# A change to a kernel

A Trainium2 kernel in raw Bass. Each change is traced through the code before it is run; then its result is given, and at the end why.

## The inputs

From the reference program:

~~~python
kernel_name = 'mk_gnn_ffn_d1_gnn_r8_6fe119'
~~~

The reference program's inputs, by name, type and shape:

~~~text
x: float32 [6250, 256]
src: int32 [200000]
dst: int32 [200000]
edge_attr_2: float32 [200000, 2]
L0_gnn_W_forward: float32 [64, 256]
L0_gnn_W_reverse: float32 [64, 256]
L0_gnn_attn_forward: float32 [1, 4, 64]
L0_ffn_gate_w: float32 [256, 16]
L0_ffn_gate_b: float32 [16]
L0_ffn_w1: float32 [16, 256, 512]
L0_ffn_b1: float32 [16, 512]
L0_ffn_w2: float32 [16, 512, 256]
L0_ffn_b2: float32 [16, 256]
L0_ffn_gamma: float32 [256]
L0_ffn_beta: float32 [256]
~~~

## The kernel

This version passes the check below. Parts that the changes do not touch are left out, as marked.

~~~python
from contextlib import ExitStack
import concourse.bass as bass
from concourse import mybir
F32 = mybir.dt.float32
BF16 = mybir.dt.bfloat16
I32 = mybir.dt.int32
U32 = mybir.dt.uint32
ALU = mybir.AluOpType
ACT = mybir.ActivationFunctionType
AX = mybir.AxisListType
ds = bass.ds
P = 128
# ... lines 13 to 27 left out
EDGES = 200000
K = 16
CHUNK = K * P
RING = 2
EARLY = 1
EARLY_SETS = 8
NCH = -(-EDGES // (CHUNK * RING)) * RING
NIT = NCH // RING
# ... lines 36 to 41 left out
K_LAST = -(-(EDGES - (NCH - 1) * CHUNK) // P)
EXTRA = 8192
assert UPC * HEADS * W <= 512 and K_LAST > EARLY_SETS and EARLY < RING
# ... lines 45 to 70 left out
def after(eng, sem, count):
    if isinstance(count, int) and count <= 0:
        return
    eng.wait_ge(sem, count)
# ... lines 75 to 96 left out
def build(nc, x, src, dst, attr, w_fwd, w_rev, w_fwd_t, w_rev_t, attn_t, gate_w, gate_b,
          w1, b1, w2, b2, gamma, beta, out):
    table = nc.dram_tensor("node_table", (NP, ROW), F32).ap()
    dispatched = nc.dram_tensor("dispatched", (SLOTS, XROW), F32).ap()
    expert_rows = nc.dram_tensor("expert_rows", (2 * NP, D), F32).ap()
    with ExitStack() as whole:
        def tensors(ctx):
            def sb(name, shape, dt=F32):
                return ctx.enter_context(nc.sbuf_tensor(name, shape, dt))
            def ps(name, shape, dt=F32):
                return ctx.enter_context(nc.psum_tensor(name, shape, dt))
            def sem(name):
                return ctx.enter_context(nc.semaphore(name))
            return sb, ps, sem
        sb, _, sem = tensors(whole)
        ident = sb("ident", [P, P])
        ones = sb("ones", [P, P])
        eps = sb("eps", [P, 1])
        iota_w = sb("iota_w", [P, W])
        token_rows = sb("token_rows", [P, NT, D])
        expert_f = sb("expert_f", [P, NJ])
        expert_of_tile = sb("expert_of_tile", [1, NJ], I32)
        row_of_tile = sb("row_of_tile", [1, NJ], I32)
        more_turns = sb("more_turns", [1, 1], I32)
        run_end = sb("run_end", [1, E], I32)
        pad_row = sb("pad_row", [P, XROW])
        sent = [sem("rows_sent0"), sem("rows_sent1")]
        shared = sb("shared", [P, max(HEADS * (NP + W), E * FC * D + R5 * KC * F + E * FC + D + E * D)])
        w2_sb = shared[:, 0:E * FC * D].rearrange("p (e c d) -> p e c d", e=E, c=FC)
        tail = E * FC * D + R5 * KC * F
        b1_sb = shared[:, tail:tail + E * FC]
        beta_sb = shared[:, tail + E * FC:tail + E * FC + D]
        b2_at = tail + E * FC + D
        b2_sb = shared[:, b2_at:b2_at + E * D].rearrange("p (e d) -> p e d", e=E)
        w2_loaded = sem("second_weights_loaded")
        s_b1 = sem("biases_loaded")
        s_beta = sem("beta_loaded")
        s_x = [sem(f"x_loaded{v}") for v in range(4)]
        routed = sem("tiles_routed")
        padded = sem("padding_written")
        returned = sem("expert_rows_complete")
        block = whole.enter_context(nc.Block(no_gpsimd_drain=True))
        with ExitStack() as graph:
            gsb, _, _ = tensors(graph)
            acc = shared[0:MSG, 0:HEADS * (NP + W)].rearrange("p (h n) -> p h n", h=HEADS)
            run_max = gsb("run_max", [P, K, HEADS])
            neg_shift = gsb("neg_shift", [P, 1])
            gate_w_sb = gsb("gate_w_sb", [P, KC, E])
            gate_b_sb = gsb("gate_b_sb", [P, E])
            earlier = gsb("earlier", [P, P], BF16)
            ones_b = gsb("ones_b", [P, P], BF16)
            iota_e = gsb("iota_e", [P, E])
            pad_expert = gsb("pad_expert", [P, 1])
            pad_far = gsb("pad_far", [P, 1])
            stage_edges(nc, tensors, locals())
            slots_ready = sem("slots_ready")
            constants = sem("constants3")
            run_known = sem("run_ends_ready")
            with ExitStack() as nodes:
                node_sb, _, _ = tensors(nodes)
                xs = node_sb("xs", [P, R5, XROW])
                stage_nodes(nc, tensors, locals())
                stage_experts(nc, tensors, locals())
def stage_edges(nc, tensors, g):
    block = g["block"]
    x, src, dst, attr, table, dispatched = (g[n] for n in ("x", "src", "dst", "attr", "table", "dispatched"))
    ident, ones, eps, iota_w, token_rows, acc, run_max, neg_shift = (
        g[n] for n in ("ident", "ones", "eps", "iota_w", "token_rows", "acc", "run_max", "neg_shift"))
    with ExitStack() as edges:
        esb, _, esem = tensors(edges)
        attr_all = esb("attr_all", [P, 2, NCH * K])
        dst_rel = esb("dst_rel", [P, NCH * K])
        firsts = esb("firsts", [1, NU], I32)
        extras = esb("extras", [1, NCH], I32)
        before = esb("before", [1, NCH], I32)
        behind = esb("behind", [P, NU])
        s_x = g["s_x"]
        index = esb("index", [P, RING, K], I32)
        rows = esb("rows", [P, RING, K, ROW])
        chunk_at = 4 * MOST * ROW - EARLY * K * ROW
        assert EARLY_SETS * ROW <= chunk_at and chunk_at + 5 * NCH <= (RING - EARLY) * K * ROW
        index_ready = [esem(f"index_ready{s}") for s in range(RING)]
        gathered = [esem(f"gathered{s}") for s in range(RING)]
        prepared = esem("edges_prepared")
        def gather(pool, s, ks, done):
            for k in ks:
                pool.indirect_dma_start(out=rows[:, s, k, :], out_offset=None, in_=table,
                                        in_offset=bass.IndirectOffsetOnAxis(ap=index[:, s, k:k + 1], axis=0))\
                    .then_inc(done, 16)
        with ExitStack() as ctx:
            sb, ps, sem = tensors(ctx)
            dst_i = dst_rel[:, :].bitcast(I32)
            attn_sb = sb("attn_sb", [HD, HEADS])
            w_all = sb("w_all", [P, KC, ROW])
            stats = sb("stats", [P, 2, MOST, 6])
            mv = sb("mv", [P, 3, MOST, 2])
            rstd = sb("rstd", [P, 4, MOST])
            lohi = sb("lohi", [P, 2, NU])
            x_tr = sb("x_tr", [P, 3 * 2 * D])[:, :]\
                .rearrange("p (v w c n) -> p v w c n", v=3, w=2, c=KC)
            tab = rows[:, :, :, :].rearrange("p s k r -> p (s k r)")[:, 0:4 * MOST * ROW]\
                .rearrange("p (v u r) -> p v u r", v=4, u=MOST)
            spare = attr_all[:, :, :].rearrange("p d c -> p (d c)")
            w_nat = spare[0:HD, 0:2 * D].rearrange("p (d n) -> p d n", d=2)
            tab_max = sb("tab_max", [P, 2, HEADS])
            ten = sb("ten", [P, 10])
            ten_max = sb("ten_max", [10, 1])
            lohi_c = sb("lohi_c", [P, 2, 7])
            row = [lohi[0:1, 0, :], lohi[0:1, 1, :], behind[0:1, :]]
            chunk = rows[:, EARLY:RING, :, :].rearrange("p s k r -> p (s k r)")[0:1, chunk_at:chunk_at + 5 * NCH]\
                .rearrange("p (m c) -> p m c", m=5)
            span = before
            small = sb("small", [1, 16])
            p_xt = ps("p_xt", [P, 3, 512])
            p_tab = ps("p_tab", [P, 3, 512])
            p_a = ps("p_a", [P, 512])
            p_b = ps("p_b", [P, 512])
            p_c = p_xt[:, 2, :]
            p_d = p_tab[:, 2, :]
            s_edge = sem("destinations_loaded")
            s_attr = sem("edge_weights_loaded")
            s_w = sem("weights_loaded")
            s_ident = sem("ident_ready")
            s_chain = sem("dve_steps")
            s_eps = sem("eps_ready")
            s_bn = sem("stats_ready")
            s_mv = sem("mean_var_ready")
            s_sd = sem("deviation_ready")
            s_rstd = sem("rstd_ready")
            s_xt = sem("x_transposed")
            s_xtc = sem("x_t_copied")
            s_tab = sem("table_tile_done")
            s_tabc = [sem("table_tiles_copied_act"), sem("table_tiles_copied_dve")]
            s_max = sem("table_max_taken")
            s_stored = [sem(f"table_stored{v}") for v in range(4)]
            s_wp = sem("weight_steps_pe")
            s_wd = sem("weight_steps_dve")
            s_mp = sem("ranges_and_maxima_moved")
            s_lohi = sem("range_steps")
            s_ten = sem("maxima_columns")
            s_tenc = sem("maxima_reduced")
            s_shift = sem("shift_value")
            s_init = sem("pool_steps")
            part_of = [max(i for i in range(NPART) if PARTS[i] <= t) for t in range(NT)]
            pairs = -(-NT // 2)
            triples = -(-NT // TRIPLE)
            def pair(q):
                return range(2 * q, min(2 * q + 2, NT))
            def triple(j):
                return range(TRIPLE * j, min(TRIPLE * j + TRIPLE, NT))
            def by_act(j):
                return j % 3 == 2
            def copied(n):
                return (s_tabc[0], n // 3), (s_tabc[1], n - n // 3)
            def copied_part(i):
                return copied(-(-PARTS[i + 1] // TRIPLE))
            def rows_of(dram, i):
                a, b = PARTS[i], PARTS[i + 1]
                return dram[a * P:b * P, :].rearrange("(u p) d -> p u d", p=P)
            @block.sync
            def _(sp):
                def load(i):
                    sp.dma_start(token_rows[:, PARTS[i]:PARTS[i + 1], 0:D], rows_of(x, i)).then_inc(s_x[i % 4], 16)
                for d, (nat, tr) in enumerate(((g["w_fwd"], g["w_fwd_t"]), (g["w_rev"], g["w_rev_t"]))):
                    sp.dma_start(w_nat[:, d, :], nat).then_inc(s_w, 16)
                    sp.dma_start(w_all[:, :, d * COLS:d * COLS + HD],
                                 tr.rearrange("(c p) f -> p c f", p=P)).then_inc(s_w, 16)
                sp.dma_start(attn_sb[:, :], g["attn_t"]).then_inc(s_w, 16)
                for i in range(NPART):
                    after(sp, s_x[i % 4], 16 * (i // 4))
                    load(i)
                sp.dma_start(dst_i[:, :], dst).then_inc(s_edge, 16)
                for s in range(RING):
                    sp.dma_start(index[:, s, :], src[s]).then_inc(index_ready[s], 16)
                sp.wait_ge(s_wp, 1)
                sp.dma_start(attr_all[:, :, :], attr).then_inc(s_attr, 16)
                for i in range(NPART):
                    for copies, n in copied_part(i):
                        sp.wait_ge(copies, n)
                    sp.dma_start(rows_of(table, i), tab[:, i % 4, 0:PARTS[i + 1] - PARTS[i], :])\
                      .then_inc(s_stored[i % 4], 16)
            @block.gpsimd
            def _(pool):
                pool.memset(ident[:, :], 0.0).then_inc(s_init, 1)
                pool.wait_ge(s_init, 1)
                pool.affine_select(out=ident[:, :], in_=ident[:, :], compare_op=ALU.not_equal, fill=1.0,
                                   base=0, pattern=[[-1, P]], channel_multiplier=1).then_inc(s_ident, 1)
                pool.memset(ones[:, :], 1.0).then_inc(s_ident, 1)
                pool.iota(iota_w[:, :], pattern=[[1, W]], base=0, channel_multiplier=0,
                          allow_small_or_imprecise_dtypes=True).then_inc(s_ident, 1)
                pool.memset(acc[:, 1:HEADS, :], 0.0).then_inc(s_init, 1)
                for v in range(4):
                    pool.wait_ge(s_stored[v], 16 * ((NPART + 3 - v) // 4))
                pool.wait_ge(s_max, 2 * NPART)
                for s in range(EARLY + 1):
                    pool.wait_ge(index_ready[s], 16)
                    gather(pool, s, range(K if s < EARLY else EARLY_SETS), gathered[s])
            @block.scalar
            def _(act):
                def copy(q):
                    n = len(pair(q))
                    act.wait_ge(s_xt, q + 1)
                    if q >= 3:
                        act.wait_ge(s_tab, (2 * q - 5) // TRIPLE + 1)
                    act.activation(x_tr[:, q % 3, 0:n, :, :].rearrange("p w c n -> p (w c n)"),
                                   p_xt[:, q % 3, 0:n * D], ACT.Copy).then_inc(s_xtc, 1)
                def table_copy(j):
                    i = part_of[TRIPLE * j]
                    act.wait_ge(s_tab, j + 1)
                    act.wait_ge(s_rstd, i + 1)
                    if i >= 4:
                        act.wait_ge(s_stored[i % 4], 16 * (i // 4))
                        act.wait_ge(s_max, 2 * (i - 3))
                    for t in triple(j):
                        u = t - PARTS[i]
                        m = t % TRIPLE
                        last = act.activation(tab[:, i % 4, u, :], p_tab[:, j % 3, m * ROW:(m + 1) * ROW], ACT.Copy,
                                              scale=rstd[:, i % 4, u:u + 1])
                    last.then_inc(s_tabc[0], 1)
                def deviation(i):
                    n = PARTS[i + 1] - PARTS[i]
                    act.wait_ge(s_mv, i + 1)
                    if i >= 4:
                        for copies, m in copied_part(i - 4):
                            act.wait_ge(copies, m)
                    act.activation(rstd[:, i % 4, 0:n], mv[:, i % 3, 0:n, 1], ACT.Sqrt, bias=eps[:, 0:1])\
                       .then_inc(s_sd, 1)
                act.wait_ge(s_eps, 1)
                act.activation(ten_max[:, :], eps[0:10, :], ACT.Sqrt, bias=eps[0:10, 0:1])
                deviated, given = 0, 2
                for q in range(pairs):
                    copy(q)
                    if q < 2:
                        deviation(q)
                        deviated = q + 1
                    while given < triples and -(-(TRIPLE * given + 1) // 2) + 2 <= q:
                        table_copy(given)
                        given += 3
                    if q >= 2 and deviated < NPART and 2 * q >= PARTS[deviated - 1]:
                        deviation(deviated)
                        deviated += 1
                while deviated < NPART:
                    deviation(deviated)
                    deviated += 1
                while given < triples:
                    table_copy(given)
                    given += 3
            @block.tensor
            def _(pe):
                pe.wait_ge(s_ident, 1)
                for _ in range(16):
                    pe.transpose(p_tab[:, 2, 0:P], ident[:, :], ident[:, :])
                pe.wait_ge(s_w, 5 * 16)
                for d in range(2):
                    for c in range(KC):
                        last = pe.matmul(p_a[:, (2 * d + c) * HEADS:(2 * d + c + 1) * HEADS],
                                         w_nat[:, d, c * P:(c + 1) * P], attn_sb[:, :], start=True, stop=True)
                last.then_inc(s_wp, 1)
                def transpose(q):
                    after(pe, s_xtc, q - 2)
                    for t in pair(q):
                        pe.wait_ge(s_x[part_of[t] % 4], 16 * (part_of[t] // 4 + 1))
                        for c in range(KC):
                            at = (t % 2) * D + c * P
                            last = pe.transpose(p_xt[:, q % 3, at:at + P], token_rows[:, t, c * P:(c + 1) * P],
                                                ident[:, :])
                    last.then_inc(s_xt, 1)
                def product(t):
                    q, j, m = t // 2, t // TRIPLE, t % TRIPLE
                    pe.wait_ge(s_xtc, q + 1)
                    if t == 0:
                        pe.wait_ge(s_wd, 2)
                    if m == 0 and j >= 3:
                        copies, n = copied(j - 2)[0 if by_act(j) else 1]
                        pe.wait_ge(copies, n)
                    for c in range(KC):
                        last = pe.matmul(p_tab[:, j % 3, m * ROW:(m + 1) * ROW], x_tr[:, q % 3, t % 2, c, :],
                                         w_all[:, c, :], start=(c == 0), stop=(c == KC - 1))
                    if t == triple(j)[-1]:
                        last.then_inc(s_tab, 1)
# ... lines 377 to 419 left out
            def _(dve):
                done = [0]
                def link(ins):
                    done[0] += 1
                    ins.then_inc(s_chain, 1)
                    dve.wait_ge(s_chain, done[0])
# ... lines 426 to 536 left out
                link(dve.tensor_tensor(most, most, base, ALU.subtract))
                link(dve.tensor_copy(span[:, :], most))
                link(dve.tensor_single_scalar(span[:, :], span[:, :], WSH, ALU.logical_shift_right))
                link(dve.tensor_copy(count, span[:, :]))
                link(dve.scalar_tensor_tensor(out=count, in0=count, scalar=1.0, in1=widest, op0=ALU.add,
                                              op1=ALU.mult))
                link(dve.memset(most, 1.0))
                link(dve.tensor_tensor_scan(until, most, count, 0.0, ALU.mult, ALU.add))
                link(dve.tensor_tensor(until, until, count, ALU.subtract))
                dve.tensor_copy(before[:, :], until)
                link(dve.scalar_tensor_tensor(out=count, in0=count, scalar=float(EXTRA), in1=base, op0=ALU.mult,
                                              op1=ALU.add))
                dve.tensor_copy(extras[:, :], count)
                dve.wait_ge(s_mp, 5)
                for h, (lo_b, behind_b) in enumerate(((p_a, p_c), (p_b, p_tab[:, 1, :]))):
                    half = slice(h * (NU // 2), (h + 1) * (NU // 2))
                    dve.tensor_tensor(by_unit[:, half, :], by_unit[:, half, :],
                                      lo_b[:, 0:NU // 2].unsqueeze(2).broadcast_to([P, NU // 2, KU]),
                                      ALU.subtract)
                    dve.tensor_copy(behind[:, half], behind_b[:, 0:NU // 2])
                dve.wait_ge(s_mp, 4)
                link(dve.tensor_copy(small[:, 10:16], p_d[0:1, P + 4:P + 10]))
                link(dve.tensor_scalar(small[:, 0:4], p_d[0:1, P:P + 4], small[:, 14:15], None, ALU.mult))
                link(dve.scalar_tensor_tensor(out=small[:, 4:8], in0=small[:, 10:14], scalar=small[:, 15:16],
                                              in1=small[:, 0:4], op0=ALU.mult, op1=ALU.add))
                link(dve.tensor_reduce(small[:, 8:9], small[:, 4:8], AX.X, ALU.max))
                dve.tensor_scalar(small[:, 9:10], small[:, 8:9], -1.0, HEADROOM, ALU.mult, ALU.add)\
                   .then_inc(s_shift, 1)
                dve.wait_ge(s_mp, 6)
                dve.wait_ge(s_init, 2)
                dve.tensor_copy(neg_shift[:, :], p_d[:, 2 * P:2 * P + 1]).then_inc(prepared, 1)
        with ExitStack() as ctx:
            sb, ps, sem = tensors(ctx)
            msg = sb("msg", [P, K, MSG])
            hot = sb("hot", [P, K, W])
            hot_ex = sb("hot_ex", [P, K, HEADS, W])
            raw = sb("raw", [P, K, HEADS])
            score = sb("score", [P, 2, K, HEADS])
            rel_x = sb("rel_x", [P, K])
            iota_x = sb("iota_x", [P, W])
            p_part = ps("p_part", [P, K, HD])
            p_win = ps("p_win", [P, 512])
            p_extra = ps("p_extra", [P, 512])
            p_x = p_extra[:, 0:HEADS * W]
            p_dve = ps("p_dve", [P, 512])
            p_attr = ps("p_attr", [P, 512])
            p_ex = ps("p_ex", [P, 512])
            iota_p = p_dve[:, 0:W]
            rev_p = p_dve[:, W:W + K * HEADS].rearrange("p (k h) -> p k h", k=K)
            attr_p = p_attr[:, 0:2 * K].rearrange("p (d k) -> p d k", d=2)
            ex_p = p_ex[:, 0:K * HEADS].rearrange("p (k h) -> p k h", k=K)
            turns = sem("pool_turns")
            rev_score = sem("reverse_scores_ready")
            attr_ready = sem("edge_weights_ready")
            rev_part = sem("reverse_part_ready")
            fwd_part = sem("forward_part_ready")
            raw_ready = sem("raw_scores_ready")
            msg_ready = sem("messages_ready")
            hot_ready = sem("hot_ready")
            max_taken = sem("max_taken")
            score_ready = sem("score_ready")
            exp_ready = sem("exp_ready")
            val_ready = sem("weighted_hot_ready")
            summed = sem("window_summed")
            added = sem("window_added")
            x_hot = sem("extra_hot_ready")
            x_summed = sem("extra_window_summed")
            s_iota = sem("iota_in_psum")
            def chunks(eng, begin, step, begun=0):
                loaded = begin(0)
                for s in range(begun, RING):
                    step(s, s, 0, loaded)
                with eng.Fori(1, NIT - 2) as it:
                    loaded = begin(it)
                    for s in range(RING):
                        step(it * RING + s, s, it, loaded)
                for it in range(NIT - 2, NIT):
                    loaded = begin(it)
                    for s in range(RING):
                        step(it * RING + s, s, it, loaded)
            def final(c):
                return isinstance(c, int) and c == NCH - 1
            def arrived(c, it):
                return 16 * (K * it + (K_LAST if final(c) else K))
            def load(eng, ap, most):
                return nc.values_load_multi_w_load_instructions(
                    ap, engines=[eng.engine], min_val=0, max_val=most)[1]
            def load_own(eng, ap, most):
                return nc.values_load_multi_w_load_instructions(
                    ap, engines=[eng.engine], min_val=0, max_val=most,
                    skip_runtime_bounds_check_because="made on the chip from node numbers below N")[1]
            def sum_units(pe, psum, weighted, units):
                per = K // units
                for k in range(K):
                    u = k // per
                    last = pe.matmul(psum[0:MSG, u * HEADS * W:(u + 1) * HEADS * W], msg[:, k, :],
                                     weighted[:, k, :, :].rearrange("p h w -> p (h w)"),
                                     start=(k % per == 0), stop=(k % per == per - 1))
                return last
            @block.sync
            def _(sp):
                def step(c, s, it, _):
                    after(sp, gathered[s], 16 * K * it)
                    sp.dma_start(index[:, s, :], src[c] if isinstance(c, int)
                                 else src[ds(c, 1)].rearrange("a p k -> (a p) k")).then_inc(index_ready[s], 16)
                chunks(sp, lambda it: None, step, RING)
            @block.gpsimd
            def _(pool):
# ... lines 645 to 650 stand in the diff
                pool.wait_ge(prepared, 1)
                chunks(pool, lambda it: None, step, EARLY)
            @block.scalar
            def _(act):
                def step(c, s, it, _):
                    after(act, msg_ready, c)
                    act.activation(attr_p, attr_all[:, :, ds(c * K, K)], ACT.Copy)\
                       .then_inc(attr_ready, 1)
                    act.wait_ge(score_ready, c + 1)
                    after(act, val_ready, c)
                    act.activation(ex_p, score[:, s, :, :], ACT.Exp, bias=neg_shift[:, 0:1])\
                       .then_inc(exp_ready, 1)
                act.wait_ge(prepared, 1)
                chunks(act, lambda it: None, step)
            @block.tensor
            def _(pe):
                def begin(it):
                    return load_own(pe, extras[:, ds(it * RING, RING)], EXTRA * (MAXWIN + 2))
                def step(c, s, it, loaded):
                    pe.wait_ge(msg_ready, c + 1)
                    pe.wait_ge(val_ready, c + 1)
                    after(pe, added, UPC * c)
                    sum_units(pe, p_win[:, :], hot_ex[:, :, :, :], UPC).then_inc(summed, 1)
                    with pe.If(loaded[s] > EXTRA - 1):
                        ahead, = load(pe, before[:, ds(c, 1)], NCH * (MAXWIN + 1))
                        with pe.Fori(0, loaded[s] >> 13) as j:
                            pe.wait_ge(x_hot, ahead + j + 1)
                            sum_units(pe, p_x, hot_ex[:, :, :, :], 1).then_inc(x_summed, 1)
                        pe.nop()
                chunks(pe, begin, step)
            @block.vector
            def _(dve):
                def begin(it):
                    return load_own(dve, extras[:, ds(it * RING, RING)], EXTRA * (MAXWIN + 2))
                def first_of(word):
                    return nc.s_assert_within(word & (EXTRA - 1), 0, NP - 1)
                def add_window(psum, node):
                    to = acc[:, :, ds(node, W)]
                    return dve.tensor_tensor(to, to, psum.rearrange("p (h w) -> p h w", h=HEADS), ALU.add)
                def step(c, s, it, loaded):
                    dve.wait_ge(gathered[s], arrived(c, it))
                    dve.wait_ge(attr_ready, c + 1)
                    dve.tensor_tensor(rows[:, s, :, 0:COLS], rows[:, s, :, 0:COLS],
                                      attr_p[:, 0, :].unsqueeze(2).broadcast_to([P, K, COLS]), ALU.mult)\
                       .then_inc(fwd_part, 1)
                    dve.tensor_tensor(p_part[:, :, :], rows[:, s, :, COLS:COLS + HD],
                                      attr_p[:, 1, :].unsqueeze(2).broadcast_to([P, K, HD]), ALU.mult)\
                       .then_inc(rev_part, 1)
                    dve.tensor_tensor(rev_p, rows[:, s, :, COLS + HD:ROW],
                                      attr_p[:, 1, :].unsqueeze(2).broadcast_to([P, K, HEADS]), ALU.mult)\
                       .then_inc(rev_score, 1)
                    if isinstance(c, int) and c == 0:
                        dve.wait_ge(s_iota, 1)
                    after(dve, val_ready, c)
                    dve.tensor_tensor(hot[:, :, :],
                                      dst_rel[:, ds(c * K, K)].unsqueeze(2).broadcast_to([P, K, W]),
                                      iota_p.unsqueeze(1).broadcast_to([P, K, W]), ALU.is_equal)\
                       .then_inc(hot_ready, 1)
                    dve.wait_ge(fwd_part, c + 1)
                    dve.wait_ge(rev_score, c + 1)
                    dve.tensor_tensor(raw[:, :, :], rows[:, s, :, HD:COLS], rev_p, ALU.add).then_inc(raw_ready, 1)
                    dve.wait_ge(raw_ready, c + 1)
                    dve.scalar_tensor_tensor(out=score[:, s, :, :], in0=raw[:, :, :], scalar=0.2, in1=raw[:, :, :],
                                             op0=ALU.mult, op1=ALU.max).then_inc(score_ready, 1)
                    if not isinstance(c, int) or c > 0:
                        finish(c - 1, (s - 1) % RING)
                    dve.wait_ge(score_ready, c + 1)
                    after(dve, max_taken, c)
                    real = K_LAST if final(c) else K
                    dve.tensor_tensor(run_max[:, 0:real, :], run_max[:, 0:real, :], score[:, s, 0:real, :], ALU.max)\
                       .then_inc(max_taken, 1)
                    dve.wait_ge(rev_part, c + 1)
                    after(dve, summed, c)
                    dve.tensor_tensor(msg[:, :, 0:HD], rows[:, s, :, 0:HD], p_part[:, :, :], ALU.add)\
                       .then_inc(msg_ready, 1)
                    dve.wait_ge(hot_ready, c + 1)
                    dve.wait_ge(exp_ready, c + 1)
                    dve.tensor_tensor(
                        hot_ex[:, :, :, :],
                        hot[:, :, :].unsqueeze(2).broadcast_to([P, K, HEADS, W]),
                        ex_p.unsqueeze(3).broadcast_to([P, K, HEADS, W]), ALU.mult)\
                       .then_inc(val_ready, 1)
                    extra_windows(c, s, loaded[s])
                def finish(c, s):
                    words = load_own(dve, firsts[:, ds(c * UPC, UPC)], NP - 1)
                    dve.wait_ge(summed, c + 1)
                    for u in range(UPC):
                        after(dve, added, c * UPC + u)
                        add_window(p_win[0:MSG, u * HEADS * W:(u + 1) * HEADS * W], words[u])\
                            .then_inc(added, 1)
                def extra_windows(c, s, word):
                    with dve.If(word > EXTRA - 1):
                        ahead, = load(dve, before[:, ds(c, 1)], NCH * (MAXWIN + 1))
                        dve.wait_ge(summed, c + 1)
                        here = dst_rel[:, ds(c * K, K)]
                        dve.tensor_scalar(rel_x[:, :], here, float(W), FAR, ALU.is_lt, ALU.mult)
                        dve.tensor_copy(iota_x[:, :], iota_w[:, :])
                        dve.drain()
                        dve.tensor_tensor(rel_x[:, :], rel_x[:, :], here, ALU.add)
                        dve.drain()
                        dve.tensor_tensor(rel_x[:, :].rearrange("p (u k) -> p u k", u=UPC),
                                          rel_x[:, :].rearrange("p (u k) -> p u k", u=UPC),
                                          behind[:, ds(c * UPC, UPC)].unsqueeze(2).broadcast_to([P, UPC, KU]),
                                          ALU.add)
                        dve.drain()
                        with dve.Fori(0, word >> 13) as j:
                            dve.tensor_tensor(hot[:, :, :],
                                              rel_x[:, :].unsqueeze(2).broadcast_to([P, K, W]),
                                              iota_x[:, :].unsqueeze(1).broadcast_to([P, K, W]), ALU.is_equal)
                            dve.drain()
                            dve.tensor_tensor(
                                hot_ex[:, :, :, :],
                                hot[:, :, :].unsqueeze(2).broadcast_to([P, K, HEADS, W]),
                                ex_p.unsqueeze(3).broadcast_to([P, K, HEADS, W]), ALU.mult)\
                               .then_inc(x_hot, 1)
                            dve.tensor_scalar(iota_x[:, :], iota_x[:, :], float(W), None, ALU.add)
                            dve.wait_ge(x_summed, ahead + j + 1)
                            node = nc.s_assert_within(first_of(word) + j * W, 0, NP - 1)
                            add_window(p_x[0:MSG, :], node)
                            dve.drain()
                        dve.nop()
                dve.memset(msg[:, :, HD:MSG], 1.0)
                dve.tensor_copy(iota_p, iota_w[:, :]).then_inc(s_iota, 1)
                chunks(dve, begin, step)
                finish(NCH - 1, RING - 1)
def stage_nodes(nc, tensors, g):
# ... lines 777 to 787 left out
    with ExitStack() as ctx:
# ... lines 789 to 869 left out
        def final(i):
            return isinstance(i, int) and i == NG - 1
# ... lines 872 to 928 left out
        def _(act):
# ... lines 930 to 955 left out
            def step(i, v, k):
                if first(i):
                    totals(i)
                if not final(i):
# ... lines 960 to 962 left out
                if not final(i):
                    transposed(i + 1)
                    if not final(i + 1):
# ... lines 966 to 979 left out
        def _(pe):
# ... lines 981 to 1025 left out
            def step(i, v, k):
                counts(i)
                if not final(i):
                    sums(i + 1, GB, U)
                    router(i + 1)
                    if not final(i + 1):
# ... lines 1032 to 1039 left out
        def _(dve):
# ... lines 1041 to 1052 left out
            done = [0]
            def link(ins):
                done[0] += 1
                ins.then_inc(s_chain, 1)
                dve.wait_ge(s_chain, done[0])
# ... lines 1058 to 1080 left out
            def slots(i, v):
# ... lines 1082 to 1099 left out
                if final(i):
# ... lines 1101 to 1125 left out
            def best_two(i, v, k):
# ... lines 1127 to 1147 left out
                if final(i):
# ... lines 1149 to 1179 left out
            def step(i, v, k):
# ... lines 1181 to 1183 left out
                if not final(i):
# ... lines 1185 to 1189 left out
                if not final(i):
# ... lines 1191 to 1211 left out
            reached, begun, row_to, tile_no, expert = (cmp[:, others, :], start[:, others], row_f[:, others],
# ... lines 1213 to 1217 left out
            link(dve.tensor_reduce(begun, reached, AX.X, ALU.add))
            link(dve.tensor_tensor(begun, tile_no, begun, ALU.subtract))
            link(dve.tensor_scalar(begun, begun, full[:, 0:1], float(-FIRST), ALU.add, ALU.add))
            link(dve.tensor_scalar(row_to, expert, float(CAP), None, ALU.mult))
            link(dve.scalar_tensor_tensor(out=row_to, in0=begun, scalar=float(P), in1=row_to,
# ... lines 1223 to 1725 left out
~~~

## The check

Each version is built for the chip and then run in the instruction-level simulator with its race detector on. The run must end, and the outputs must be finite and agree with the reference within bounds. A version can fail by a data race, a semaphore race, a deadlock, NaN or inf, wrong values, a read of memory that it has not written, or a refusal by the build. The simulator fills memory that was never written with NaN and refuses most reads of bytes that still belong to an earlier tile. The race detector takes semaphore waits and drains, with what follows from them, as order. Queue order serves between TensorE's matmuls and transposes, except in the row-tile case below; on another engine it does not order a compute instruction's write after an earlier compute instruction's read, whatever the distance. It also counts as data races, when nothing orders them, two engines on one PSUM bank and 32-partition quadrant, reads included; two matmuls from different row tiles of one tiling mode into one bank and quadrant; and two Pool instructions in which different Q7 cores both read or both write the same 16 partitions, the cores being counted from each operand's start partition. A wait on an engine's compute instruction covers its earlier compute instructions. Most reads of SBUF or PSUM bytes last written under another tensor's name are refused, padding included.

## Change 1, to the kernel above

~~~diff
--- before.py
+++ after.py
@@ -645,6 +645,7 @@
                 def step(c, s, it, _):
                     pool.wait_ge(index_ready[s], 16 * (it + 1))
                     after(pool, msg_ready, c - RING + 1)
+                    after(pool, gathered[1 - s], 16 * (K * (it + s) - 1))
                     settle(pool, turns)
                     begun = EARLY_SETS if isinstance(c, int) and c == EARLY else 0
                     gather(pool, s, range(begun, K_LAST if final(c) else K), gathered[s])
~~~

### Trace

1. The diff has one hunk, in the gpsimd `step` of the edge loop. It adds `after(pool, gathered[1 - s], 16 * (K * (it + s) - 1))` between the wait on `msg_ready` and `settle(pool, turns)`. It touches semaphore `gathered[0]` or `gathered[1]` on the Pool queue. No buffer, PSUM bank, shape or increment changes.

2. Sizes. CHUNK is 16*128 = 2048, RING is 2, and NCH is ceil(200000/4096)*2 = 98, so NIT is 49. The last chunk, 97, starts at edge 198656 and has 1344 edges, so K_LAST is 11.

3. Who increments `gathered`? Only `gather`, whose `pool.indirect_dma_start(...).then_inc(done, 16)` runs once per `k`. A full chunk adds 256 to its slot. The prologue issues 16 gathers into slot 0 and `EARLY_SETS` = 8 into slot 1. `step` for c = 1 begins at `k` = 8 and adds the other 8.

4. First trips. `chunks(pool, ..., step, EARLY)` starts at c = 1, s = 1, it = 0. The new wait is on `gathered[0]` for 16*(16*1-1) = 240. Chunk 0 brings this semaphore to 256. At c = 2, s = 0, it = 1, the wait is on `gathered[1]` for 16*(16-1) = 240, and chunk 1 brings it to 256. No negative count arises, since s = 0 with it = 0 is skipped.

5. Middle and last trips. At c = 50, it = 25, s = 0, the wait is `gathered[1]` >= 16*399 = 6384, and chunk 49 ends at 6400. At c = 51, s = 1, it is `gathered[0]` >= 16*415 = 6640, and chunk 50 ends at 6656. At c = 97, it = 48, s = 1, it is `gathered[0]` >= 16*783 = 12528, and chunk 96 ends at 12544. The reduced K_LAST affects only slot 1 after its last new wait, so every target is reachable.

6. Can the Pool queue wait for ever? The gathers of chunk c-1 precede the wait in Pool order. Their indices were awaited by `index_ready[s]` before they were issued, and from chunk 2 on their ring slot was guarded by `msg_ready`. They need nothing from chunk c. Sync reloads `index` only after the full `16 * K * it`. No cycle forms.

7. Is the register form legal? In `Fori`, `it` is symbolic, `after` goes directly to `wait_ge`, and the expression is linear like `16 * (it + 1)` and `arrived`. This closes on the printed uses.

8. Which increments can meet the value? Every target is exactly one DMA short of a chunk. For c = 1, sixteen gathers share `gathered[0]` with no completion wait between them, and 240 is their total less 16. Does the order of the queue make this the first fifteen? The Trainium skill's DMA page says that two DMAs through the same engine are not ordered in their writes and nothing orders DMAs across the 16 engines. It also says that with several DMAs in flight on one semaphore, a later one's engine increments can fill the count. So 240 can be reached with partial counts of several. Different increments can meet this wait.

9. Do the existing waits have the same shape? Vector waits for `arrived`, 256*(it+1) before the last chunk, and the final slot 1 total is 16*(16*48+11) = 12464. Sync waits for 256*it. Those are full totals of everything issued up to then: the next gathers into a slot need `index_ready[s]`, whose load follows Sync's full wait. `s_x` and `s_stored` also keep one DMA outstanding per semaphore. The added target is the only printed wait inside an outstanding batch.

10. Does the partial wait damage data? No read is licensed by it alone: Vector still waits for its whole chunk, and slot reuse still waits on `msg_ready` and the fully awaited index load. The values stay as before, so neither wrong data nor a data race arises. The check nevertheless counts an ambiguous wait as a fault in itself.

11. Neighbours: `settle(pool, turns)` is not defined in the printed lines, but the new line alters no count of `turns`. No space or operand is added.

12. Forecast: liveness, ranges and data order hold. The fault that remains is the wait at 240 on `gathered[0]`, already at c = 1, which any fifteen of sixteen unordered gathers can satisfy. It is expected to be reported as a semaphore race, with some doubt whether the detector takes gathers on a single Pool queue as completing in order.

Verdict before the run: it fails with a semaphore race (chance of passing: 23 in 100).

### Result

The version failed with a semaphore race.

~~~text
SemaphoreRace: Pool (I-1138) waits for semaphore $114 gathered0 >= 240, which can be met by Pool (I-126) (incremented it to 16), Pool (I-129) (incremented it to 32), Pool (I-132) (incremented it to 48), Pool (I-135) (incremented it to 64), Pool (I-138) (incremented it to 80), Pool (I-141) (incremented it to 96), Pool (I-144) (incremented it to 112), Pool (I-147) (incremented it to 128), Pool (I-150) (incremented it to 144), Pool (I-153) (incremented it to 160), Pool (I-156) (incremented it to 176), Pool (I-159) (incremented it to 192), Pool (I-162) (incremented it to 208), Pool (I-165) (incremented it to 224), Pool (I-168) (incremented it to 240) and also by Pool (I-129) (incremented it to 32), Pool (I-132) (incremented it to 48), Pool (I-135) (incremented it to 64), Pool (I-138) (incremented it to 80), Pool (I-141) (incremented it to 96), Pool (I-144) (incremented it to 112), Pool (I-14
~~~

## Trying a fix

Step 8 found this fault: Pool I-1138 is the wait at c = 1 for `gathered0 >= 240`, which fifteen of the sixteen gathers can meet with or without I-126. The repair must ask for all sixteen, 256; the cut message needs nothing more.

~~~diff
--- before.py
+++ after.py
@@ -646,5 +646,5 @@
                     pool.wait_ge(index_ready[s], 16 * (it + 1))
                     after(pool, msg_ready, c - RING + 1)
-                    after(pool, gathered[1 - s], 16 * (K * (it + s) - 1))
+                    after(pool, gathered[1 - s], 16 * K * (it + s))
                     settle(pool, turns)
                     begun = EARLY_SETS if isinstance(c, int) and c == EARLY else 0
~~~

The target becomes the full total of chunk c-1: 256 at c = 1 and c = 2, 12544 at c = 97. Every increment issued by then is counted, and later gathers into that slot follow this wait on Pool. The reduced K_LAST concerns slot 1 only after its last such wait, at c = 96 for 12288. The gathers of chunk c-1 need nothing from chunk c, so a deadlock is unlikely. Little risk remains. Chance of passing: 95 in 100.

The patched version passed the check.

The run confirms that full totals on `gathered` pass; the patched version was not run on a chip. The patch cures the ambiguity and gives up the overlap that the change allowed: the next chunk's gathers in `step` no longer start while a gather of the chunk before is open. "The repair must ask for all sixteen" is too strong: a wait for fifteen fixed gathers on a semaphore of their own would also name its increments.

## Why change 1 failed

The rule that decides the case: on a semaphore that only DMAs raise, an increment that a wait does not count is safe only when it is ordered after the wait or after the counted increments. The gather left out of the count, which need not be the last one issued, was ordered after neither; the Trainium skill's DMA page says that nothing orders DMAs across the SDMA engines. Before the change, the printed waits on `gathered` were all for full totals.

On a chip the failing wait could pass with another gather open, but no access rests on it: Vector still waits for `arrived`, and slot reuse for `msg_ready` and `index_ready[s]`. By the code only the checker objects; not run on a chip.

The trace in hindsight. The forecast was right, and step 8 decided it. The result settles step 12's doubt: the detector does not take gathers on one Pool queue as completing in order. The pass of the patched version bears out step 6 as well: with the full total the Pool queue does not wait for ever. Step 10's finding that data order survives the partial wait is code reading, which the message neither confirms nor denies. Step 11 left `settle` unprinted, and nothing rested on it.

To carry over. When a change adds a wait on a semaphore shared by several DMAs in flight, compare its target with the full total issued by then: a lower target is safe only where each increment that it leaves out is ordered after the wait or after the increments that it counts, and issue on one Pool queue does not give that order.
